# A change to a kernel

A Trainium2 kernel in raw Bass. Each change is traced through the code before it is run; then its result is given, and at the end why.

## The inputs

The reference program's inputs, by name, type and shape:

~~~text
x: float32 [3125, 256]
src: int32 [53125]
dst: int32 [53125]
edge_type_200: int32 [53125]
edge_weight: float32 [53125]
L0_gnn_Ws: float32 [4, 256, 64]
L0_gnn_bs: float32 [4, 64]
L0_gnn_aw: float32 [4, 129]
L0_gnn_ab: float32 [4]
L0_ffn_gate_w: float32 [256, 16]
L0_ffn_gate_b: float32 [16]
L0_ffn_w1: float32 [16, 256, 512]
L0_ffn_w2: float32 [16, 256, 512]
L0_ffn_w3: float32 [16, 512, 256]
L1_gnn_rel_emb: float32 [200, 256]
L1_gnn_weight_neighbor: float32 [256, 256]
L1_gnn_a: float32 [768, 1]
L1_gnn_W3: float32 [768, 768]
L1_gnn_loop_weight: float32 [256, 256]
L1_gnn_evolve_loop_weight: float32 [256, 256]
L1_ffn_attention_mask: float32 [8, 1, 1, 256]
L1_ffn_wr: float32 [256, 1]
L1_ffn_br: float32 [1]
L1_ffn_w1: float32 [256, 1024]
L1_ffn_b1: float32 [1024]
L1_ffn_w2: float32 [1024, 256]
L1_ffn_b2: float32 [256]
~~~

## The kernel

This version passes the check below. Parts that the changes do not touch are left out, as marked.

~~~python
from contextlib import ExitStack
import numpy as np
import concourse.bass as bass
from concourse import mybir
F32 = mybir.dt.float32
I32 = mybir.dt.int32
BF16 = mybir.dt.bfloat16
ALU = mybir.AluOpType
ACT = mybir.ActivationFunctionType
AX = mybir.AxisListType
P = 128
DEPTH = 4
TPG = 4
TPUS = (1, 2)
class Chain:
    def __init__(self, eng, sem):
        self.eng, self.sem, self.n, self.i, self.per = eng, sem, 0, None, 0
    def value(self):
        return self.n if self.i is None else self.i * self.per + (self.n - self.start * self.per)
    def link(self, ins):
        ins.then_inc(self.sem, 1)
        self.n += 1
        self.eng.wait_ge(self.sem, self.value())
    def enter(self, i, per, start=0):
        self.i, self.per, self.at, self.start = i, per, self.n, start
# ... lines 26 to 28 left out
def build(nc, a, out):
    N, D = a["x"].shape
    E = a["src"].shape[0]
    NT = -(-N // P)
# ... lines 33 to 35 left out
    H, _, O = a["L0_gnn_Ws"].shape
    R = a["L1_gnn_rel_emb"].shape[0]
    NE, _, FH = a["L0_ffn_w1"].shape
    FF = a["L1_ffn_w1"].shape[1]
    KD = D // P
    MT = (2 * N + NE * (P - 1)) // P
    MT += -MT % DEPTH
# ... lines 43 to 49 stand in the diff
    assert NT % CH == 0 and D == 2 * P and H * O == D and R > P
# ... lines 51 to 58 stand in the diff
    def sb(name, shape, dt=F32, c=ctx):
        return c.enter_context(nc.sbuf_tensor(name, shape, dt))
    def ps(name, shape, c):
        return c.enter_context(nc.psum_tensor(name, shape, F32))
    phase_sems = []
    def sem(name):
        phase_sems.append(nc.alloc_semaphore(name=name))
        return phase_sems[-1]
# ... lines 67 to 70 left out
    X = sb("X", [P, NT, D])
    wcol = sb("wcol", [P, 3 * KD])
    relrow = sb("relrow", [P, R])
    relT = sb("relT", [P, KD, R])
    wts = sb("wts", [P, 2, NT])
# ... lines 76 to 81 stand in the diff
    padrow = sb("padrow", [P, NT])
# ... lines 83 to 89 stand in the diff
        def pipeline(eng, ahead, behind, step):
            for s in range(-ahead, depth):
                step(s, None)
            with eng.Fori(1, G // depth - 1) as q:
                for r in range(depth):
                    step(None, (q, r))
            for s in range((G // depth - 1) * depth, G + behind):
                step(s, None)
        def locate(s, dyn, shift):
            if dyn is None:
                g = s + shift
                return None if g < 0 or g >= G else (g, g // depth, g % depth)
            q, r = dyn
            return q * depth + (r + shift), q + (r + shift) // depth, (r + shift) % depth
        def back(eng, s, g, n, per=1, extra=0):
            if not isinstance(g, int) or g - n >= 0:
                eng.wait_ge(s, (g - n + 1) * per + extra)
        return pipeline, locate, back
    by_tiles = ring(NT, CH)
# ... lines 109 to 114 stand in the diff
            ins = nc.vector.bn_stats(sixes[:, at, :].rearrange("p a s -> p (a s)"),
                                     X[:, at, :].rearrange("p a d -> p (a d)"))
        return ins
    class Dense:
        def __init__(self, tag, c, width):
# ... lines 120 to 125 left out
            self.spread, self.std, self.normed, self.turned, self.copied, self.product, self.used = (
                sem(tag + "_" + n) for n in ("spread", "std", "normed", "turned", "copied", "product", "used"))
# ... lines 128 to 178 left out
        def run_pe(self, pe, weight):
            def step(s, dyn):
                nxt, now = (self.locate(s, dyn, d) for d in (1, 0))
                if nxt is not None:
                    self.transposes(pe, nxt)
                if now is not None:
                    self.products(pe, now, weight)
# ... lines 186 to 189 left out
        def run_dve(self, dve, use):
            def step(s, dyn):
                soon, now = (self.locate(s, dyn, d) for d in (2, 0))
                if soon is not None:
                    self.norm(dve, soon)
                if now is not None:
                    dve.wait_ge(self.product, now[0] + 1)
                    use(now)
            self.pipeline(dve, 2, 0, step)
    class Sort:
        def __init__(self, tag, c, rows, cols, buckets, unit, units, oh=None, run=None, psum=None):
# ... lines 201 to 214 left out
        def vector(self, dve, link, bucket, tile_of_unit, where, parts, placed):
            B, rows, cols, v = self.B, self.rows, self.cols, nc.vector
            oh, run, s, si = self.oh, self.run, self.small, self.smalli
# ... lines 218 to 268 left out
    ST = [g * TPG for g in GROUPS]
# ... lines 270 to 281 left out
    etype1 = sb("etype1", [P, ST[1]])
    relscore1 = sb("relscore1", [P, ST[1]])
    class EdgeSort:
# ... lines 285 to 331 left out
        def starts(self, dve, link, work, total, earlier):
# ... lines 333 to 373 left out
            delta, step = by_block(flat[7]), by_block(flat[5])
# ... lines 375 to 447 left out
        def turn(self, pe, lines, banks):
# ... lines 449 to 482 left out
    with ExitStack() as c:
# ... lines 484 to 493 left out
        rows = work[0:EP, 0:2 * CB * ROWS].rearrange("p (k c r) -> p k c r", k=2, c=CB)
# ... lines 495 to 503 left out
        loaded, xloaded, consts, zeroed = sem("edges_loaded"), sem("x_loaded"), sem("consts"), sem("x_zeroed")
        chain = sem("chain1")
        dn = Dense("ln0", c, W0)
        wcat = sb("wcat", [P, KD, W0], c=c)
# ... lines 508 to 514 stand in the diff
            def _(sp):
                flat = "(p c) -> p c"
# ... lines 517 to 545 left out
            def _(pool):
# ... lines 547 to 551 left out
                g.memset(eps[:, :], 1e-5).then_inc(consts, 1)
                g.memset(padrow[:, :], 0.0).then_inc(consts, 1)
                g.iota(iota[:, :], [[1, R]], base=0, channel_multiplier=0,
                       allow_small_or_imprecise_dtypes=True).then_inc(consts, 1)
                g.iota(quad[:, :], [[1, KC]], base=0, channel_multiplier=KC,
                       allow_small_or_imprecise_dtypes=True).then_inc(consts, 1)
                g.iota(dump[:, :], [[SROWS * KC, NBLK]], base=CHUNKS, channel_multiplier=0,
                       allow_small_or_imprecise_dtypes=True).then_inc(consts, 1)
                g.iota(unumber[:, :], [[P, 4]], base=0, channel_multiplier=1,
                       allow_small_or_imprecise_dtypes=True).then_inc(consts, 1)
                pool.wait_ge(consts, 10)
                g.affine_select(out=ident[:, :], in_=ident[:, :], compare_op=ALU.not_equal, fill=1.0, base=0,
                                pattern=[[-1, P]], channel_multiplier=1).then_inc(consts, 1)
                g.affine_select(out=before[:, :], in_=before[:, :], compare_op=ALU.is_gt, fill=0.0, base=0,
                                pattern=[[1, P]], channel_multiplier=-1).then_inc(consts, 1)
                g.affine_select(out=padrow[:, NT - 1:NT], in_=padrow[:, NT - 1:NT], compare_op=ALU.is_gt, fill=1.0,
# ... lines 568 to 573 stand in the diff
                pool.wait_ge(es.addressed, 1)
                for k in range(NBLK):
                    es.scatter(pool, k, ordered)
            @block.vector
            def _(dve):
                ch = Chain(dve, chain)
# ... lines 580 to 586 stand in the diff
                es.runs(link).then_inc(es.totals, 1)
                es.starts(dve, link, work, psS[:, 0, :], psS[:, 1, :])
# ... lines 589 to 600 left out
                dve.sem_inc(wready, 1)
# ... lines 602 to 607 left out
                dn.moments(dve, link, 0, 0, NT)
                def features(at):
# ... lines 610 to 620 stand in the diff
                es.unpack(dve, link, banks, seg[0][:, :], other[0][:, :], (weight0[:, :],))
            @block.scalar
            def _(act):
                act.wait_ge(blank_set, 2)
                for k in range(NBLK):
                    es.keep(act, k, psS[:, 2, :], ordered)
# ... lines 627 to 633 stand in the diff
                for k in range(NBLK):
                    es.place(pe, k, rows, moved, psS[:, 2, :])
                pe.wait_ge(wready, 1)
# ... lines 637 to 661 stand in the diff
            @block.sync
# ... lines 663 to 680 stand in the diff
                def step(s, dyn):
                    at = locate(s, dyn, 0)
                    if at is None:
                        return
                    g, q, r = at
                    back(pool, S["summed"], g, DEPTH)
                    pool.wait_ge(S["gidx_ready"], g + 1)
                    hold(pool, "pool")
                    for t in range(TPG):
                        pool.indirect_dma_start(
                            out=rows[:, r, t, 0:width], out_offset=None, in_=table,
                            in_offset=bass.IndirectOffsetOnAxis(ap=gidx[:, r, t:t + 1], axis=0))\
                            .then_inc(fetched[r], 16)
                pipeline(pool, 0, 0, step)
            @block.vector
            def _(dve):
# ... lines 697 to 703 left out
                def onehots(at):
                    g, q, r = at
                    back(dve, S["summed"], g, DEPTH)
                    v.tensor_tensor(oh[:, r, :, :], seg[l][:, bass.ds(g * TPG, TPG)].unsqueeze(2).to_broadcast([P, TPG, P]),
                                    psI[:, 0:P].unsqueeze(1).to_broadcast([P, TPG, P]), ALU.is_equal)\
                        .then_inc(S["oh_ready"], 1)
# ... lines 710 to 714 left out
                def add(at, tiles, j):
                    g, q, r = at
                    if j == 0:
                        dve.wait_ge(S["summed"], g + 1)
                    if not (isinstance(g, int) and g == 0 and j == 0):
                        dve.wait_ge(S["added"], g * units + j)
                    d = acc[:, bass.ds(tiles[j], 1), :].rearrange("p a w -> p (a w)")
                    v.tensor_tensor(d, d, psO[:, units * (r % (4 // units)) + j, 0:accw], ALU.add).then_inc(S["added"], 1)
                def step(s, dyn):
# ... lines 724 to 735 stand in the diff
                        post["payload"][0](dve, v, now, rows, psA, sc, S)
                    if nxt is not None and post.get("onehots"):
                        post["onehots"](v, nxt, rows, psI, S)
                    if now is not None and len(post["payload"]) > 1:
                        post["payload"][1](dve, v, now, rows, psA, sc, S)
                pipeline(dve, 2, 2, step)
            @block.scalar
            def _(act):
                def indices(at):
                    g, q, r = at
                    if not isinstance(g, int) or g >= DEPTH:
                        act.wait_ge(fetched[r], q * (16 * TPG))
                        hold(act, "act")
                    nc.scalar.activation(gidx[:, r, :], other[l][:, bass.ds(g * TPG, TPG)], ACT.Copy)\
                        .then_inc(S["gidx_ready"], 1)
                def step(s, dyn):
                    soon, nxt, now = (locate(s, dyn, d) for d in (3, 1, 0))
                    if now is not None:
                        post["exp"](act, now, rows, psA, sc, S)
                    if nxt is not None:
                        g, q, r = nxt
                        act.wait_ge(S["turned"], g + 1)
                        back(act, S["own_e"], g, 2)
                        nc.scalar.activation(ohT[:, r % 2, :, :].rearrange("p t n -> p (t n)"), psT[:, :],
                                             ACT.Copy).then_inc(S["ohT_ready"], 1)
                    if soon is not None:
# ... lines 762 to 767 stand in the diff
                def step(s, dyn):
# ... lines 769 to 801 stand in the diff
    with ExitStack() as c2:
        acc0 = sb("acc0", [P, NT, A0], c=c2)
        with ExitStack() as c:
# ... lines 805 to 811 stand in the diff
                sp.dma_start(abb[:, :], a["L0_gnn_ab"].partition_broadcast(P)).then_inc(S["table_done"], 16)
            def l0_bulk(dve, S, link):
                v = nc.vector
                dve.wait_ge(S["table_done"], 32)
                full = [P, ST[0], H]
                el = weight0[:, :].unsqueeze(2).to_broadcast(full)
                link(v.tensor_tensor(edge_term[:, :, :], el,
                                     awe[:, :, 2 * O:2 * O + 1].rearrange("p h o -> p o h").to_broadcast(full),
# ... lines 820 to 843 stand in the diff
                nc.scalar.activation(spread(psA, r), sc[:, r % 2, :, :], ACT.Exp).then_inc(S["weight"], 1)
                nc.scalar.activation(rows[:, r, :, D:D + H], sc[:, r % 2, :, :], ACT.Exp)\
                    .then_inc(S["weight_kept"], 1)
            def l0_payload(dve, v, at, rows, psA, sc, S):
                g, q, r = at
                dve.wait_ge(S["weight"], g + 1)
# ... lines 850 to 858 stand in the diff
            gw = sb("gw", [P, KD, NE], c=c)
# ... lines 860 to 878 left out
            rel_loaded, w3_loaded, spent_free, rel_t, rel_c, rel_p = (
# ... lines 880 to 884 left out
            with nc.Block() as block:
                @block.sync
                def _(sp):
# ... lines 888 to 890 left out
                    rest = expert_in.rearrange("(p s) d -> p s d", p=P)
# ... lines 892 to 1016 left out
            with ExitStack() as cc:
# ... lines 1018 to 1057 left out
                pipeline, locate, back = ring(MT, DEPTH)
                with nc.Block() as block:
                    @block.sync
                    def _(sp):
                        def step(s, dyn):
                            t, q, r = locate(s, dyn, 0)
                            back(sp, S["turned"], t, DEPTH)
                            sp.dma_start(xs[:, r, :], expert_in[bass.ds(t * P, P), :]).then_inc(xland[r], 16)
                            back(sp, S["y"], t, DEPTH)
                            hold(sp, "sp")
                            e = sp.value_load(texp[0:1, bass.ds(t, 1)], min_val=0, max_val=NE - 1)
                            for w, d in ((w1s, a["L0_ffn_w1"]), (w2s, a["L0_ffn_w2"]), (w3s, a["L0_ffn_w3"])):
                                sp.dma_start(w[:, r, :, :], d[bass.ds(e, 1), :, :]
                                             .rearrange("e (j p) n -> p (e j) n", p=P)).then_inc(wland[r], 16)
# ... lines 1072 to 1179 left out
    with ExitStack() as c4:
        acc1 = sb("acc1", [P, NT, A1], c=c4)
        relW = sb("relW", [P, 2, D], c=c4)
        loops = sb("loops", [P, NT, 2 * D], c=c4)
        with ExitStack() as c:
# ... lines 1185 to 1191 stand in the diff
                              sb("token_rows1", [P, NT, D], c=cc))
                wl = flat[:, NT * D:NT * D + 2 * KD * D].rearrange("p (j n) -> p j n", j=KD)
                psL = ps("psL", [P, 2, 512], cc)
# ... lines 1195 to 1201 stand in the diff
                    @block.sync
                    def _(sp):
                        sp.dma_start(wn[:, :, 0:D], a["L1_gnn_weight_neighbor"].rearrange("(j p) n -> p j n", p=P))\
                            .then_inc(wloaded, 16)
                        for e, w in enumerate(("L1_gnn_loop_weight", "L1_gnn_evolve_loop_weight")):
                            sp.dma_start(wl[:, :, e * D:(e + 1) * D], a[w].rearrange("(j p) n -> p j n", p=P))\
                                .then_inc(wl_loaded, 16)
                        def store(s, dyn):
                            t, q, r = dn.locate(s, dyn, 0)
                            sp.wait_ge(fready, t + 1)
                            sp.dma_start(table1[bass.ds(t * P, P), :], frow[:, r, :]).then_inc(fstored[r], 16)
# ... lines 1213 to 1229 left out
                    def _(dve):
# ... lines 1231 to 1241 left out
                        def mix(i):
                            dve.wait_ge(token_have, i + 1)
                            for j in range(2):
                                for k in range(CH):
                                    t = bass.ds(i * CH + k, 1)
                                    xt, row = (m.rearrange("p a d -> p (a d)")
# ... lines 1248 to 1251 left out
                        def moments(i):
# ... lines 1253 to 1255 left out
                            steps = [1]
                            dve.wait_ge(moment_steps, i * (dn.LINKS) + 1)
                            def link(ins):
                                steps[0] += 1
                                ins.then_inc(moment_steps, 1)
# ... lines 1261 to 1277 stand in the diff
                                    dn.scalar_std(act, 0, 0, CH)
# ... lines 1279 to 1298 stand in the diff
                        for b, n in ((0, P), (1, R - P)):
                            for j in range(KD):
                                ins = pe.matmul(psR[0:n, b * D:(b + 1) * D], relT[:, j, b * P:b * P + n],
                                                wn[:, j, 0:D], start=(j == 0), stop=(j == KD - 1))
                        ins.then_inc(rel_p, 1)
                        pe.wait_ge(wready, 1)
                        pe.wait_ge(wl_loaded, 32)
                        def step(s, dyn):
                            nxt, now = (dn.locate(s, dyn, d) for d in (1, 0))
                            if nxt is not None:
                                dn.transposes(pe, nxt)
                            if now is not None:
                                t, q, r = now
                                pe.wait_ge(dn.copied, t + 1)
                                bank(pe, loop_kept, now)
                                for j in range(KD):
                                    ins = pe.matmul(psL[:, r % 2, :], dn.xT[:, r, j, :], wl[:, j, :],
                                                    start=(j == 0), stop=(j == KD - 1))
                                ins.then_inc(looped, 1)
                                dn.products(pe, now, wn)
# ... lines 1319 to 1346 stand in the diff
                nc.scalar.activation(sc[:, r % 2, :, :], sc[:, r % 2, :, :], ACT.Exp).then_inc(S["weight"], 1)
            def l1_scale(act, at, oh, S):
                g, q, r = at
                act.wait_ge(tail, g * 2 + 2)
                act.wait_ge(S["turned"], g + 1)
                act.wait_ge(S["counted"], g + 1)
                for t in range(TPG):
                    ins = nc.scalar.activation(oh[:, r, t, :], oh[:, r, t, :], ACT.Copy,
                                               scale=inverse[:, r % 2, t:t + 1])
                ins.then_inc(S["payload"], 1)
            def l1_inverse(dve, v, at, rows, psA, sc, S):
                g, q, r = at
                dve.wait_ge(S["weight"], g + 1)
                if not isinstance(g, int) or g >= 2:
                    dve.wait_ge(S["payload"], g - 1)
                v.reciprocal(inverse[:, r % 2, :], sc[:, r % 2, :, 0]).then_inc(tail, 1)
            def l1_share(dve, v, at, rows, psA, sc, S):
                g, q, r = at
# ... lines 1365 to 1373 stand in the diff
            deg = sb("deg", [P, 2, NT], c=c)
            upd = sb("upd", [P, CH, D], c=c)
            psC = ps("psC", [P, 2, 512], c)
            psG = ps("psG", [P, 2, 512], c)
            chain, updated = sem("chain5"), sem("updated")
            cready, cturned, ccopied, gsum = sem("c_ready"), sem("c_turned"), sem("c_copied"), sem("g_sum")
            added, clamped, looped = sem("u_added"), sem("u_clamped"), sem("u_looped")
            pipeline, locate, back = by_tiles
            with nc.Block() as block:
                @block.vector
# ... lines 1384 to 1390 stand in the diff
                        t, q, r = locate(s, dyn, 0)
                        b = r % 2
                        at = bass.ds(t, 1)
                        xt, agg, loop, evolve = (m.rearrange("p a w -> p (a w)") for m in (
                            X[:, at, :], acc1[:, at, 0:D], loops[:, at, 0:D], loops[:, at, D:2 * D]))
                        v.scalar_tensor_tensor(xt, loop, deg[:, 0, at], xt, ALU.mult, ALU.add).then_inc(looped, 1)
                        dve.wait_ge(gsum, t + 1)
                        v.tensor_tensor(upd[:, r, :], psG[:, b, 0:D], agg, ALU.add).then_inc(added, 1)
                        dve.wait_ge(looped, t * 2 + 1)
                        v.scalar_tensor_tensor(xt, evolve, deg[:, 1, at], xt, ALU.mult, ALU.add).then_inc(looped, 1)
# ... lines 1401 to 1404 left out
                        dve.wait_ge(added, t + 1)
# ... lines 1406 to 1411 left out
                def _(act):
                    def step(s, dyn):
                        soon, nxt = (locate(s, dyn, d) for d in (2, 1))
                        if nxt is not None:
                            t, q, r = nxt
                            act.wait_ge(cturned, t + 1)
                            back(act, gsum, t, CH)
                            nc.scalar.activation(cntT[:, r, 0, :], psC[:, r % 2, 0:P], ACT.Copy)
                            nc.scalar.activation(cntT[0:R - P, r, 1, :], psC[0:R - P, r % 2, P:2 * P], ACT.Copy)\
                                .then_inc(ccopied, 1)
                        if soon is not None:
                            t, q, r = soon
# ... lines 1424 to 1430 stand in the diff
                def _(pe):
                    def step(s, dyn):
                        nxt, now = (locate(s, dyn, d) for d in (1, 0))
                        if nxt is not None:
                            t, q, r = nxt
                            pe.wait_ge(cready, t + 1)
                            bank(pe, ccopied, nxt)
                            pe.transpose(psC[:, r % 2, 0:P], cnt[:, r, 0:P], ident[:, :])
                            pe.transpose(psC[0:R - P, r % 2, P:2 * P], cnt[:, r, P:R], ident[:, :])\
                                .then_inc(cturned, 1)
                        if now is not None:
                            t, q, r = now
                            pe.wait_ge(ccopied, t + 1)
                            bank(pe, added, now)
                            pe.matmul(psG[:, r % 2, 0:D], cntT[:, r, 0, :], relW[:, 0, :], start=True, stop=False)
                            pe.matmul(psG[:, r % 2, 0:D], cntT[0:R - P, r, 1, :], relW[0:R - P, 1, :], start=False,
                                      stop=True).then_inc(gsum, 1)
                    pipeline(pe, 1, 0, step)
            end_phase()
    with ExitStack() as c:
        dn = Dense("ln4", c, 1)
# ... lines 1452 to 1459 left out
        score = sb("score", [P, NT], c=c)
# ... lines 1461 to 1477 left out
        with nc.Block() as block:
# ... lines 1479 to 1504 left out
            def _(dve):
# ... lines 1506 to 1521 left out
                for t in range(NT):
                    own = score[:, t:t + 1]
# ... lines 1524 to 1647 left out
~~~

## The check

Each version is built for the chip and then run in the instruction-level simulator with its race detector on. The run must end, and the outputs must be finite and agree with the reference within bounds. A version can fail by a data race, a semaphore race, a deadlock, NaN or inf, wrong values, a read of memory that it has not written, or a refusal by the build. The simulator fills memory that was never written with NaN and refuses most reads of bytes that still belong to an earlier tile.

## Change 1, to the kernel above

~~~diff
--- before.py
+++ after.py
@@ -43,7 +43,8 @@
     W0 = D + 2 * H
     A0 = D + H
     W1 = D + 2
-    A1 = W1 + R
+    T1 = 3 * D + 2
+    A1 = D + R
     CH = 5
     NCH = NT // CH
     SELECTED = max(1, N // 2) - 1
@@ -51,8 +52,8 @@
     ctx = ExitStack()
     def dram(name, shape, dt):
         return nc.dram_tensor(name, shape, dt).ap()
-    table0 = dram("table0", (NT * P, W0), F32)
-    table1 = dram("table1", (NT * P, W1), F32)
+    table0 = dram("table0", (NT * P, A0), F32)
+    table1 = dram("table1", (NT * P, T1), BF16)
     expert_in = dram("expert_in", (MT * P, D), F32)
     expert_out = dram("expert_out", (MT * P, D), F32)
     score_d = dram("score_d", (NT * P, 1), F32)
@@ -76,6 +77,9 @@
     tokslot = sb("tokslot", [P, 2 * NT], I32)
     unit_tile = [sb(f"unit_tile{l}", [P, 512 // TPUS[l]], I32) for l in range(2)]
     ident = sb("ident", [P, P])
+    ident_b = sb("ident_b", [P, P], BF16)
+    own = [sb(f"own{l}", [P, NT, h, 3], BF16) for l, h in enumerate((H, 1))]
+    own_f = [sb(f"own_f{l}", [P, 2, NT, h]) for l, h in enumerate((H, 1))]
     iota = sb("iota", [P, R])
     ones = sb("ones", [P, P])
     before = sb("before", [P, P])
@@ -83,7 +87,7 @@
     eps = sb("eps", [P, 1])
     sixes = sb("sixes", [P, NT, 6])
     norm_of = sb("norm_of", [P, 4, NT])
-    turn = {e: ctx.enter_context(nc.semaphore(f"turn_{e}")) for e in ("pool", "dve", "act", "sp")}
+    turn = {e: ctx.enter_context(nc.semaphore(f"turn_{e}")) for e in ("pool", "dve", "act", "sp", "pe")}
     def hold(eng, name):
         eng.sem_inc(turn[name], 1)
     def ring(G, depth):
@@ -109,6 +113,13 @@
     def bank(eng, s, at):
         t, q, r = at
         by_tiles[2](eng, s, t, next(n for n in range(1, CH + 1) if (r - n) % CH % 2 == r % 2))
+    def split_own(link, l):
+        v = nc.vector
+        value, rest = own_f[l][:, 0, :, :], own_f[l][:, 1, :, :]
+        link(v.tensor_copy(own[l][:, :, :, 0], value))
+        link(v.tensor_tensor(rest, value, own[l][:, :, :, 0], ALU.subtract))
+        link(v.tensor_copy(own[l][:, :, :, 1], rest))
+        link(v.tensor_tensor(own[l][:, :, :, 2], rest, own[l][:, :, :, 1], ALU.subtract))
     def halves(t0, n):
         for t in range(n):
             at = bass.ds(t0 + t, 1)
@@ -508,7 +519,7 @@
         awb = sb("awb", [P, H, 2 * O + 1], c=c)
         biasrow = sb("biasrow", [P, W0], c=c)
         awprod = sb("awprod", [P, H, O], c=c)
-        frow = sb("frow", [P, CH, W0], c=c)
+        frow = sb("frow", [P, CH, A0], c=c)
         wloaded, wready, fready, fstored = sem("wloaded"), sem("wready"), sem("fready"), [sem(f"fst{r}") for r in range(CH)]
         with nc.Block() as block:
             @block.sync
@@ -568,6 +579,7 @@
                                 base=LAST, pattern=[[0, 1]], channel_multiplier=-1).then_inc(consts, 1)
                 pool.wait_ge(consts, 13)
                 g.tensor_copy(before_b[:, :], before[:, :]).then_inc(consts, 1)
+                g.tensor_copy(ident_b[:, :], ident[:, :]).then_inc(consts, 1)
                 g.memset(blank[:, :], 0.0).then_inc(blank_set, 1)
                 g.memset(ordered[:, :, :, :], 0.0).then_inc(blank_set, 1)
                 pool.wait_ge(blanked, 32)
@@ -580,7 +592,7 @@
                 link = ch.link
                 v = nc.vector
                 v.memset(X[:, NT - 1, :], 0.0).then_inc(zeroed, 1)
-                dve.wait_ge(consts, 14)
+                dve.wait_ge(consts, 15)
                 dve.wait_ge(loaded, 64)
                 es.buckets(link, keyi, keyb, raw[:, 0, :], raw[:, 1, :])
                 link(v.tensor_copy(es.field[:, :, 1], elem[:, :]))
@@ -610,11 +622,13 @@
                     t, q, r = at
                     if not isinstance(t, int) or t >= CH:
                         dve.wait_ge(fstored[r], q * 16)
-                    v.tensor_tensor(frow[:, r, :], dn.psF[:, r % 2, 0:W0], biasrow[:, :], ALU.add)\
+                    v.tensor_tensor(frow[:, r, :], dn.psF[:, r % 2, 0:A0], biasrow[:, 0:A0], ALU.add)\
                         .then_inc(fready, 1)
-                    dve.wait_ge(fready, t + 1)
-                    dve.sem_inc(dn.used, 1)
+                    v.tensor_tensor(own_f[0][:, 0, bass.ds(t, 1), :].rearrange("p a h -> p (a h)"),
+                                    dn.psF[:, r % 2, A0:W0], biasrow[:, A0:W0], ALU.add).then_inc(dn.used, 1)
                 dn.run_dve(dve, features)
+                dve.wait_ge(dn.used, NT)
+                split_own(link, 0)
                 es1.buckets(link, keyi, keyb, raw[:, 1, :], raw[:, 0, :])
                 link(v.tensor_copy(es1.field[:, :, 1], raw[:, 2, :]))
                 link(es1.runs(link))
@@ -627,7 +641,7 @@
                 dn.run_act(act)
             @block.tensor
             def _(pe):
-                pe.wait_ge(consts, 14)
+                pe.wait_ge(consts, 15)
                 pe.wait_ge(es.totals, 1)
                 es.count(pe, psS[:, 0, :], psS[:, 1, :])
                 es.turn_units(pe, psS[:, 0, :])
@@ -637,25 +651,23 @@
                 dn.run_pe(pe, wcat)
                 es.turn(pe, lines, banks)
     end_phase()
-    def edge_phase(l, c, table, width, accw, acc, own_off, own_n, heads, post):
+    def edge_phase(l, c, table, width, accw, acc, heads, post):
         tag = f"e{l}_"
         tpu = TPUS[l]
         units = TPG // tpu
-        rows = sb(tag + "rows", [P, DEPTH, TPG, accw if l else width], c=c)
+        rows = sb(tag + "rows", [P, DEPTH, TPG, width + R if l else width], BF16 if l else F32, c=c)
         gidx = sb(tag + "gidx", [P, DEPTH, TPG], I32, c=c)
-        oh = sb(tag + "oh", [P, DEPTH, TPG, P], c=c)
-        ohT = sb(tag + "ohT", [P, 2, TPG, P], c=c)
-        ownv = sb(tag + "ownv", [P, DEPTH, units, own_n], c=c)
+        oh = sb(tag + "oh", [P, DEPTH, TPG, P], BF16, c=c)
+        ohT = sb(tag + "ohT", [P, 2, TPG, P], BF16, c=c)
         sc = sb(tag + "sc", [P, 2, TPG, heads], c=c)
-        psT = ps(tag + "psT", [P, 512], c)
+        psT = c.enter_context(nc.psum_tensor(tag + "psT", [P, 1024], BF16))[:, 0:512]
         psI = ps(tag + "psI", [P, 512], c)
         psA = ps(tag + "psA", [P, 2, 512], c)
         psO = ps(tag + "psO", [P, 4, 512], c)
         names = ("oh_ready", "turned", "ohT_ready", "own_e", "own_used", "score", "weight", "payload",
-                 "summed", "added", "gidx_ready", "counted", "table_done", "acc_zero", "weight_kept")
+                 "summed", "added", "gidx_ready", "counted", "table_done", "acc_zero", "weight_kept", "widened")
         S = {n: sem(tag + n) for n in names}
         fetched = [sem(tag + f"rows_landed{r}") for r in range(DEPTH)]
-        ownland = [sem(tag + f"own_landed{r}") for r in range(DEPTH)]
         chain = sem(tag + "chain")
         pipeline, locate, back = ring(GROUPS[l], DEPTH)
         with nc.Block() as block:
@@ -663,18 +675,8 @@
             def _(sp):
                 if post.get("sync"):
                     post["sync"](sp, S)
-                def step(s, dyn):
-                    at = locate(s, dyn, 0)
-                    if at is None:
-                        return
-                    g, q, r = at
-                    back(sp, S["own_e"], g, DEPTH)
-                    hold(sp, "sp")
-                    for j in range(units):
-                        t = sp.value_load(unit_tile[l][0:1, bass.ds(g * units + j, 1)], min_val=0, max_val=NT - 1)
-                        sp.dma_start(ownv[:, r, j, :], table[bass.ds(t * P, P), own_off:own_off + own_n])\
-                            .then_inc(ownland[r], 16)
-                pipeline(sp, 0, 0, step)
+                else:
+                    sp.wait_ge(S["acc_zero"], 2)
             @block.gpsimd
             def _(pool):
                 nc.gpsimd.memset(acc[:, NT // 2:, :], 0.0).then_inc(S["acc_zero"], 1)
@@ -724,12 +726,11 @@
                     nxt, now, last = (locate(s, dyn, d) for d in (2, 0, -2))
                     if last is not None:
                         tiles = tiles_of(last)
-                    for j in range(3):
+                    for j, score in enumerate(post["score"]):
                         if now is not None:
-                            post["score"][j](dve, v, now, rows, psA, sc, S, fetched)
-                        if last is not None:
-                            for u in range(j, units if j == 2 else min(j + 1, units)):
-                                add(last, tiles, u)
+                            score(dve, v, now, rows, psA, sc, S, fetched)
+                        if last is not None and j < units:
+                            add(last, tiles, j)
                     if nxt is not None:
                         onehots(nxt)
                     if now is not None:
@@ -762,6 +763,8 @@
                         indices(soon)
                     if now is not None and post.get("scale"):
                         post["scale"](act, now, oh, S)
+                    if now is not None and post.get("widen"):
+                        post["widen"](act, now, oh, S)
                 pipeline(act, 3, 0, step)
             @block.tensor
             def _(pe):
@@ -769,33 +772,39 @@
                     nxt, now, last = (locate(s, dyn, d) for d in (1, 0, -1))
                     if now is not None:
                         g, q, r = now
+                        hold(pe, "pe")
+                        tiles = [pe.value_load(unit_tile[l][0:1, bass.ds(g * units + j, 1)], min_val=0, max_val=NT - 1)
+                                 for j in range(units)]
                         pe.wait_ge(S["ohT_ready"], g + 1)
-                        pe.wait_ge(ownland[r], q * (16 * units) + 16 * units)
                         back(pe, S["own_used"], g, 2)
                         if post.get("spread"):
                             back(pe, S["payload"], g, 2)
+                        hold(pe, "pe")
                         for t in range(TPG):
-                            ins = pe.matmul(psA[:, r % 2, t * heads:(t + 1) * heads], ohT[:, r % 2, t, :],
-                                            ownv[:, r, t // tpu, own_n - heads:], start=True, stop=True)
+                            ins = pe.matmul(psA[:, r % 2, t * 3 * heads:(t + 1) * 3 * heads], ohT[:, r % 2, t, :],
+                                            own[l][:, bass.ds(tiles[t // tpu], 1), :, :]
+                                            .rearrange("p a h j -> p (a h j)"), start=True, stop=True)
                         ins.then_inc(S["own_e"], 1)
                     if nxt is not None:
                         g, q, r = nxt
                         pe.wait_ge(S["oh_ready"], g + 1)
                         back(pe, S["ohT_ready"], g, 1)
                         for t in range(TPG):
-                            ins = pe.transpose(psT[:, t * P:(t + 1) * P], oh[:, r, t, :], ident[:, :])
+                            ins = pe.transpose(psT[:, t * P:(t + 1) * P], oh[:, r, t, :], ident_b[:, :])
                         ins.then_inc(S["turned"], 1)
                     if last is not None:
                         g, q, r = last
                         pe.wait_ge(S["payload"], g + 1)
                         if post.get("spread"):
                             pe.wait_ge(S["weight_kept"], g + 1)
+                        if post.get("widen"):
+                            pe.wait_ge(S["widened"], g + 1)
                         for t in range(TPG):
                             u = t // tpu
                             if t % tpu == 0:
                                 back(pe, S["added"], g, 4 // units, per=units, extra=u + 1 - units)
-                            ins = pe.matmul(psO[:, units * (r % (4 // units)) + u, 0:accw], oh[:, r, t, :],
-                                            rows[:, r, t, 0:accw], start=(t % tpu == 0), stop=(t % tpu == tpu - 1))
+                            ins = post["product"](pe, psO[:, units * (r % (4 // units)) + u, :], oh, rows, r, t,
+                                                  t % tpu == 0, t % tpu == tpu - 1)
                         ins.then_inc(S["summed"], 1)
                 pipeline(pe, 1, 1, step)
         end_phase()
@@ -805,7 +814,8 @@
             edge_term = sb("edge_term", [P, ST[0], H], c=c)
             awe = sb("awe", [P, H, 2 * O + 1], c=c)
             abb = sb("abb", [P, H], c=c)
-            s_score = sem("l0_score_steps")
+            s_score, own_summed = sem("l0_score_steps"), sem("l0_own_summed")
+            wide = sb("wide_oh", [P, DEPTH, TPG, P], c=c)
             def l0_sync(sp, S):
                 sp.dma_start(awe[:, :, :].rearrange("p h o -> p (h o)"),
                              a["L0_gnn_aw"].rearrange("h o -> (h o)").partition_broadcast(P)).then_inc(S["table_done"], 16)
@@ -820,24 +830,29 @@
                                      ALU.mult))
                 link(v.tensor_tensor(edge_term[:, :, :], edge_term[:, :, :],
                                      abb[:, :].unsqueeze(1).to_broadcast(full), ALU.add))
-            def l0_pair(dve, v, at, rows, psA, sc, S, fetched):
+            def l0_own(dve, v, at, rows, psA, sc, S, fetched):
                 g, q, r = at
                 dve.wait_ge(S["own_e"], g + 1)
-                dve.wait_ge(fetched[r], q * (16 * TPG) + 16 * TPG)
-                v.tensor_tensor(sc[:, r % 2, :, :], psA[:, r % 2, 0:TPG * H].rearrange("p (t h) -> p t h", t=TPG),
-                                rows[:, r, :, D:D + H], ALU.add).then_inc(S["own_used"], 1)
+                v.tensor_reduce(sc[:, r % 2, :, :], psA[:, r % 2, 0:TPG * H * 3]
+                                .rearrange("p (t h j) -> p t h j", t=TPG, h=H), AX.X, ALU.add).then_inc(S["own_used"], 1)
             def l0_edge(dve, v, at, rows, psA, sc, S, fetched):
                 g, q, r = at
                 s = sc[:, r % 2, :, :]
                 dve.wait_ge(S["own_used"], g + 1)
-                v.tensor_tensor(s, s, edge_term[:, bass.ds(g * TPG, TPG), :], ALU.add).then_inc(s_score, 1)
+                v.tensor_tensor(s, s, edge_term[:, bass.ds(g * TPG, TPG), :], ALU.add).then_inc(own_summed, 1)
+            def l0_pair(dve, v, at, rows, psA, sc, S, fetched):
+                g, q, r = at
+                s = sc[:, r % 2, :, :]
+                dve.wait_ge(own_summed, g + 1)
+                dve.wait_ge(fetched[r], q * (16 * TPG) + 16 * TPG)
+                v.tensor_tensor(s, s, rows[:, r, :, D:D + H], ALU.add).then_inc(s_score, 1)
             def l0_clamp(dve, v, at, rows, psA, sc, S, fetched):
                 g, q, r = at
                 s = sc[:, r % 2, :, :]
                 dve.wait_ge(s_score, g + 1)
                 v.tensor_scalar(s, s, -1.0 / 20.0, 0.0, ALU.mult, ALU.min).then_inc(S["score"], 1)
             def spread(psA, r):
-                return psA[:, r % 2, TPG * H:2 * TPG * H].rearrange("p (t h) -> p t h", t=TPG)
+                return psA[:, r % 2, 3 * TPG * H:4 * TPG * H].rearrange("p (t h) -> p t h", t=TPG)
             def l0_exp(act, at, rows, psA, sc, S):
                 g, q, r = at
                 act.wait_ge(S["score"], g + 1)
@@ -850,9 +865,18 @@
                 f = rows[:, r, :, 0:D].rearrange("p t (h o) -> p t h o", h=H)
                 v.tensor_tensor(f, f, spread(psA, r).unsqueeze(3).to_broadcast([P, TPG, H, O]), ALU.mult)\
                     .then_inc(S["payload"], 1)
-            edge_phase(0, c, table0, W0, A0, acc0, D + H, H, H,
-                       dict(sync=l0_sync, bulk=l0_bulk, score=(l0_pair, l0_edge, l0_clamp), exp=l0_exp,
-                            payload=(l0_payload,), spread=True))
+            def l0_widen(act, at, oh, S):
+                g, q, r = at
+                act.wait_ge(S["oh_ready"], g + 1)
+                if not isinstance(g, int) or g >= DEPTH:
+                    act.wait_ge(S["summed"], g - (DEPTH - 1))
+                hold(act, "act")
+                nc.scalar.activation(wide[:, r, :, :], oh[:, r, :, :], ACT.Copy).then_inc(S["widened"], 1)
+            def l0_product(pe, out, oh, rows, r, t, start, stop):
+                return pe.matmul(out[:, 0:A0], wide[:, r, t, :], rows[:, r, t, :], start=start, stop=stop)
+            edge_phase(0, c, table0, A0, A0, acc0, H,
+                       dict(sync=l0_sync, bulk=l0_bulk, score=(l0_own, l0_edge, l0_pair, l0_clamp), exp=l0_exp,
+                            payload=(l0_payload,), spread=True, widen=l0_widen, product=l0_product))
         with ExitStack() as c:
             dn = Dense("ln1", c, NE)
             XN = sb("XN", [P, NT, D], c=c)
@@ -1185,7 +1209,9 @@
             with ExitStack() as cc:
                 dn = Dense("ln2", cc, W1)
                 wn = sb("wn", [P, KD, W1], c=cc)
-                frow = sb("frow1", [P, CH, W1], c=cc)
+                frow = sb("frow1", [P, CH, T1], BF16, c=cc)
+                whole = sb("whole1", [P, CH, D], c=cc)
+                rest1 = sb("rest1", [P, CH, D], c=cc)
                 psR = ps("psR", [P, 512], cc)
                 flat = acc1[:, :, :].rearrange("p t w -> p (t w)")
                 token_rows = (flat[:, 0:NT * D].rearrange("p (t d) -> p t d", t=NT),
@@ -1195,7 +1221,8 @@
                 looped, loop_kept, wl_loaded = sem("looped"), sem("loop_kept"), sem("wl_loaded")
                 token_land, token_have, mixed = [sem("tok_l0"), sem("tok_l1")], sem("tok_have"), sem("tok_mixed")
                 wloaded, wready, chain = sem("w4_loaded"), sem("w4_ready"), sem("chain4")
-                rel_p = sem("rel_product")
+                rel_p, whole_ready, high_ready, rest_ready, mid_ready = (
+                    sem("f4_" + n) for n in ("rel_product", "whole", "high", "rest", "mid"))
                 fready, fstored = sem("f4_ready"), [sem(f"f4st{r}") for r in range(CH)]
                 moment_steps = sem("moment_steps")
                 with nc.Block() as block:
@@ -1261,17 +1288,33 @@
                                 dve.wait_ge(moment_steps, i * dn.LINKS + steps[0])
                             dn.moments(dve, link, i, i * CH, CH)
                             assert steps[0] == dn.LINKS
+                        def rests(at):
+                            t, q, r = at
+                            dve.wait_ge(high_ready, t + 1)
+                            v.tensor_tensor(rest1[:, r, :], whole[:, r, :], frow[:, r, 2 + 2 * D:T1], ALU.subtract)\
+                                .then_inc(rest_ready, 1)
+                        def lows(at):
+                            t, q, r = at
+                            dve.wait_ge(mid_ready, t + 1)
+                            v.tensor_tensor(frow[:, r, 2 + D:2 + 2 * D], rest1[:, r, :], frow[:, r, 2:2 + D],
+                                            ALU.subtract).then_inc(fready, 1)
                         def step(s, dyn):
-                            soon = dn.locate(s, dyn, 2)
+                            soon, last, prior = (dn.locate(s, dyn, d) for d in (2, -1, -2))
                             if soon is not None:
                                 if soon[2] == 0:
                                     moments(soon[1])
                                 dn.norm(dve, soon)
-                        dn.pipeline(dve, 2, -2, step)
+                            if prior is not None:
+                                lows(prior)
+                            if last is not None:
+                                rests(last)
+                        dn.pipeline(dve, 2, 2, step)
+                        dve.wait_ge(dn.used, NT)
+                        split_own(link, 1)
                     @block.scalar
                     def _(act):
                         def step(s, dyn):
-                            now, last = (dn.locate(s, dyn, d) for d in (0, -1))
+                            now, last, prior = (dn.locate(s, dyn, d) for d in (0, -1, -2))
                             if now is not None:
                                 t, q, r = now
                                 if s == 0:
@@ -1279,20 +1322,30 @@
                                 if r == CH - 2 and not (isinstance(q, int) and q == NCH - 1):
                                     dn.scalar_std(act, q + 1, (q + 1) * CH, CH)
                                 dn.copy(act, now)
+                            if prior is not None:
+                                t, q, r = prior
+                                act.wait_ge(rest_ready, t + 1)
+                                nc.scalar.activation(frow[:, r, 2:2 + D], rest1[:, r, :], ACT.Copy)\
+                                    .then_inc(mid_ready, 1)
                             if last is not None:
                                 t, q, r = last
                                 act.wait_ge(dn.product, t + 1)
                                 if not isinstance(t, int) or t >= CH:
                                     act.wait_ge(fstored[r], q * 16)
-                                nc.scalar.activation(frow[:, r, :], dn.psF[:, r % 2, 0:W1], ACT.Copy)\
-                                    .then_inc(fready, 1)
-                                act.wait_ge(fready, t + 1)
-                                act.sem_inc(dn.used, 1)
+                                hold(act, "act")
+                                nc.scalar.activation(whole[:, r, :], dn.psF[:, r % 2, 0:D], ACT.Copy)\
+                                    .then_inc(whole_ready, 1)
+                                nc.scalar.activation(frow[:, r, 0:2].bitcast(F32), dn.psF[:, r % 2, D:D + 1], ACT.Copy)
+                                nc.scalar.activation(own_f[1][:, 0, bass.ds(t, 1), :].rearrange("p a h -> p (a h)"),
+                                                     dn.psF[:, r % 2, D + 1:W1], ACT.Copy).then_inc(dn.used, 1)
+                                act.wait_ge(whole_ready, t + 1)
+                                nc.scalar.activation(frow[:, r, 2 + 2 * D:T1], whole[:, r, :], ACT.Copy)\
+                                    .then_inc(high_ready, 1)
                                 act.wait_ge(looped, t + 1)
                                 hold(act, "act")
                                 nc.scalar.activation(loops[:, bass.ds(t, 1), :].rearrange("p a n -> p (a n)"),
                                                      psL[:, r % 2, :], ACT.Copy).then_inc(loop_kept, 1)
-                        dn.pipeline(act, 0, 1, step)
+                        dn.pipeline(act, 0, 2, step)
                     @block.tensor
                     def _(pe):
                         pe.wait_ge(wloaded, 16)
@@ -1319,28 +1372,39 @@
                         dn.pipeline(pe, 1, 0, step)
                 end_phase()
             inverse = sb("inverse", [P, 2, TPG], c=c)
-            steps, tail = sem("l1_steps"), sem("l1_tail")
+            mine = sb("own_sum1", [P, 2, TPG], c=c)
+            steps, tail, own_summed, leaked = (sem("l1_" + n) for n in ("steps", "tail", "own_summed", "leaked"))
             def l1_onehots(v, at, rows, psI, S):
                 g, q, r = at
-                v.tensor_tensor(rows[:, r, :, W1:A1], etype1[:, bass.ds(g * TPG, TPG)].unsqueeze(2).to_broadcast([P, TPG, R]),
+                v.tensor_tensor(rows[:, r, :, T1:T1 + R], etype1[:, bass.ds(g * TPG, TPG)].unsqueeze(2).to_broadcast([P, TPG, R]),
                                 psI[:, 0:R].unsqueeze(1).to_broadcast([P, TPG, R]), ALU.is_equal)\
                     .then_inc(S["counted"], 1)
             def l1_edge(dve, v, at, rows, psA, sc, S, fetched):
                 g, q, r = at
                 dve.wait_ge(fetched[r], q * (16 * TPG) + 16 * TPG)
-                v.tensor_tensor(sc[:, r % 2, :, :], rows[:, r, :, D:D + 1],
+                v.tensor_tensor(sc[:, r % 2, :, :], rows[:, r, :, 0:2].bitcast(F32),
                                 relscore1[:, bass.ds(g * TPG, TPG)].unsqueeze(2), ALU.add).then_inc(steps, 1)
+            def l1_own(dve, v, at, rows, psA, sc, S, fetched):
+                g, q, r = at
+                dve.wait_ge(S["own_e"], g + 1)
+                v.tensor_reduce(mine[:, r % 2, :], psA[:, r % 2, 0:TPG * 3].rearrange("p (t j) -> p t j", t=TPG),
+                                AX.X, ALU.add).then_inc(S["own_used"], 1)
             def l1_pair(dve, v, at, rows, psA, sc, S, fetched):
                 g, q, r = at
                 s = sc[:, r % 2, :, :]
-                dve.wait_ge(S["own_e"], g + 1)
+                dve.wait_ge(S["own_used"], g + 1)
                 dve.wait_ge(steps, g + 1)
-                v.tensor_tensor(s, s, psA[:, r % 2, 0:TPG].unsqueeze(2), ALU.add).then_inc(S["own_used"], 1)
+                v.tensor_tensor(s, s, mine[:, r % 2, :].unsqueeze(2), ALU.add).then_inc(own_summed, 1)
             def l1_leak(dve, v, at, rows, psA, sc, S, fetched):
                 g, q, r = at
                 s = sc[:, r % 2, :, :]
-                dve.wait_ge(S["own_used"], g + 1)
-                v.scalar_tensor_tensor(s, s, 0.01, s, ALU.mult, ALU.max).then_inc(S["score"], 1)
+                dve.wait_ge(own_summed, g + 1)
+                v.scalar_tensor_tensor(s, s, 0.01, s, ALU.mult, ALU.max).then_inc(leaked, 1)
+            def l1_shift(dve, v, at, rows, psA, sc, S, fetched):
+                g, q, r = at
+                s = sc[:, r % 2, :, :]
+                dve.wait_ge(leaked, g + 1)
+                v.tensor_tensor(s, s, s, ALU.subtract).then_inc(S["score"], 1)
             def l1_exp(act, at, rows, psA, sc, S):
                 g, q, r = at
                 act.wait_ge(S["score"], g + 1)
@@ -1365,9 +1429,14 @@
                 dve.wait_ge(tail, g * 2 + 1)
                 v.tensor_tensor(inverse[:, r % 2, :], sc[:, r % 2, :, 0], inverse[:, r % 2, :], ALU.mult)\
                     .then_inc(tail, 1)
-            edge_phase(1, c, table1, W1, A1, acc1, D, 2, 1,
-                       dict(onehots=l1_onehots, score=(l1_edge, l1_pair, l1_leak), exp=l1_exp,
-                            scale=l1_scale, payload=(l1_inverse, l1_share)))
+            def l1_product(pe, out, oh, rows, r, t, start, stop):
+                lhs, row = oh[:, r, t, :], rows[:, r, t, :]
+                pe.matmul(out[:, 0:A1], lhs, row[:, 2 + 2 * D:T1 + R], start=start, stop=False)
+                pe.matmul(out[:, 0:D], lhs, row[:, 2:2 + D], start=False, stop=False)
+                return pe.matmul(out[:, 0:D], lhs, row[:, 2 + D:2 + 2 * D], start=False, stop=stop)
+            edge_phase(1, c, table1, T1, A1, acc1, 1,
+                       dict(onehots=l1_onehots, score=(l1_own, l1_edge, l1_pair, l1_leak, l1_shift), exp=l1_exp,
+                            scale=l1_scale, payload=(l1_inverse, l1_share), product=l1_product))
         with ExitStack() as c:
             cnt = sb("cnt", [P, CH, R], c=c)
             cntT = sb("cntT", [P, CH, 2, P], c=c)
@@ -1384,7 +1453,7 @@
                 def _(dve):
                     v = nc.vector
                     link = Chain(dve, chain).link
-                    link(v.tensor_reduce(deg[:, 0, :], acc1[:, :, W1:A1], AX.X, ALU.add))
+                    link(v.tensor_reduce(deg[:, 0, :], acc1[:, :, D:A1], AX.X, ALU.add))
                     link(v.tensor_scalar(deg[:, 0, :], deg[:, 0, :], 0.0, None, ALU.is_gt))
                     link(v.tensor_scalar(deg[:, 1, :], deg[:, 0, :], -1.0, 1.0, ALU.mult, ALU.add))
                     def update(s, dyn):
@@ -1424,7 +1493,7 @@
                             back(act, cturned, t, CH)
                             hold(act, "act")
                             nc.scalar.activation(cnt[:, r, :],
-                                                 acc1[:, bass.ds(t, 1), W1:A1].rearrange("p a w -> p (a w)"),
+                                                 acc1[:, bass.ds(t, 1), D:A1].rearrange("p a w -> p (a w)"),
                                                  ACT.Copy).then_inc(cready, 1)
                     pipeline(act, 2, 0, step)
                 @block.tensor
~~~

### Trace

1. Hunks, in order.
- Constants: T1 = 3D+2 = 770, A1 = D+R. table0 is A0 wide. table1 is bf16 and T1 wide.
- New ident_b, own, own_f and turn["pe"]; helper split_own.
- Layer 0 dense: frow is A0 wide, features also writes own_f[0], and the consts waits become 15.
- edge_phase: ownv, ownland and the SP loads go. oh, ohT and psT are bf16, and rows is bf16 for l=1. PE loads tile numbers and multiplies by own[l]. The score list no longer has a fixed length of 3, with widen and product hooks.
- Layer 0: l0_own, l0_edge, l0_pair, l0_clamp, `wide`, and spread moved to 3*TPG*H.
- Layer 1 dense: frow1 is T1 wide, with whole1, rest1 and four handshakes.
- Layer 1 edge: l1_own, l1_shift, three matmuls per tile. The phase after it reads acc1 from D.

2. ident_b: is it written before use? `pool.wait_ge(consts, 13)` precedes both tensor_copy lines, so ident is complete. The copies make 14 and 15. PE waits for 15, and the transposes that use ident_b come in a later phase.

3. Layer 0 features. frow gets psF 0:A0 and own_f[0] gets A0:W0, which are H columns: the old own offset D+H. `dn.used` now rises on the second read of psF. The vector queue is strict FIFO, so the first read is not behind it. At the end `dve.wait_ge(dn.used, NT)` covers all NT writes of own_f. In split_own every op goes through link, which waits: high = bf16(value), rest = value − high, mid = bf16(rest), low = rest − mid. Each source is written and awaited first. Layer 1 calls the same helper with the name `link` of its vector function. Its definition would be in left-out lines; chain4 is there for it, and the local link in moments does not leak.

4. Own-score matmul. ohT slot [n, edge] bf16 against own [n, (h j)] bf16 gives 3*heads columns at t*3*heads. The operand dtypes match. Layer 0 ends at 12H and spread takes 12H to 16H, inside 512 for any H up to 32. l0_own views it as (t h j) and reduces j, the order in which own stores it. The tile index is tiles[t // tpu], from unit_tile at g*units+j, as SP used before. For l=1, t=2,3 take tile 1. unit_tile comes from earlier phases. Moving-operand stride is 6 bytes per tile for l=1; an SBUF operand needs only its element alignment, as the Trainium skill's SBUF page states.

5. Removed waits. ownland protected ownv only, and both are gone. SP in layer 1 waits acc_zero >= 2: the pool increments once on the half from NT//2. The other increment is in left-out lines, and the half split points to it.

6. Slots of psA. PE at g waits own_used for g-2, and with spread also payload for g-2. At g=4, bank 0: own_used >= 3 and payload >= 3. ACT wrote bank 0 for g=2 before payload 3, and DVE read it last. PE, ACT and DVE never meet in the bank. In layer 1 only l1_own reads psA, and it raises own_used.

7. Could l0_own at g+2 overwrite sc while ACT still reads it for weight_kept of g? l0_own waits own_e >= g+3. PE issues that matmul at step g+2, after step g+1 where last = g and `pe.wait_ge(S["weight_kept"], g + 1)` stands. That is ordered. In layer 1 the only exp is followed by weight, which DVE has awaited in l1_inverse.

8. The wide copy. ACT at g waits oh_ready g+1 and, from g=4, summed >= g-3, so at g=4 product 0 is finished with wide[:,0]. PE waits widened g+1 before the product. onehots for g+4 overwrites oh after summed g+1, which comes after widened g+1, so ACT's read is over. Cycle? summed >= g-3 needs PE step g-3 only, whose widened came in an earlier ACT step and whose payload came from DVE after the weight of an earlier ACT step. No cycle.

9. Score loop. Layer 0 has 4 scores and units 4: adds j=0..3. Layer 1 has 5 scores and units 2: adds j=0,1. None is lost. The chain own_used → own_summed → s_score → score has one increment per g at each link. Layer 1: own_used, steps → own_summed → leaked → score, likewise.

10. psT: [P,1024] bf16 is one 2 KiB bank, of which 512 columns are used. The transposes are 128 wide, even and aligned, so the two-slot write rule of the Trainium skill's PSUM page puts each element at its own address. Total banks 1+1+2+4 = 8.

11. Layer 1 values. l1_shift makes s = s − s = 0, so exp gives 1. Is the score lost? l1_inverse takes 1/sc and l1_share multiplies by sc, so the old factor was 1 too. l1_scale scales oh by inverse after reading `tail` at g*2+2; unfortunately-timed reads are not the question there, since `inverse` is the value 1/sc first and then share sc*(1/sc) = 1. The product thus equals the old one, and bf16 holds it exactly.

12. frow1 columns: 0:2 score bits, 2:258 mid, 258:514 low, 514:770 high. rests subtracts 514:770; ACT writes mid from rest1; lows subtracts 2:258. All agree. The product takes 514:770+R, width D+R = A1, so counts land at D; then mid and low add onto 0:D with start False in bits the first matmul set. Only t%tpu == 0 clears. A1 stays within 512 since the wider old A1 fitted. The fp32 bitcast sits at 1540r bytes in frow1, a multiple of 4. In rows the stride is 2(770+R), aligned for even R. R is 200, the first size of `L1_gnn_rel_emb`, so it is even.

13. Does the dense pipeline cycle? DVE step s: norm s+2, lows s-2, rests s-1. ACT step s: copy s, mid s-2, high s-1. At s=2: ACT mid 0 needs rests 0 (DVE step 1), which needs high 0 (ACT step 1). Lows 0 (DVE 2) needs mid 0 (ACT 2), which follows copy 2, which needs norm 2 from DVE step 0. At s=3, moments(1) and norm 5 need ACT std at step 3; ACT reaches it after mid 0 and high 1, whose needs are DVE step 1 and PE product 1. At t=5 bank picks n=1: PE waits loop_kept 5, from ACT step 5, which of PE's steps needs none past step 4. The tail runs to s=G+1 on both engines, so lows(G-1) is issued and fready reaches NT.

14. Reuse by tile t+5. ACT waits fstored[r] >= 16q; that store followed fready, hence lows, rests and mid of tile t. whole, rest1 and frow are all free. The score-column write has no increment, yet ACT's FIFO places it before high_ready, which leads to fready.

15. Space. token_rows and wl need NT*D+1024 within NT*(D+R), true for NT >= 10 with R > 128. New SBUF is about 12.5 KiB in the dense phase and 4 KiB net in layer 0; the totals depend on NT and cannot be formed.

16. Weighing: no printed line gives a fault. Remaining risks are the unseen SBUF total and the PE value_load. The riskiest new access is the wide copy against its slot's last product, closed by `act.wait_ge(S["summed"], g - (DEPTH - 1))`. A pass is the forecast.

Verdict before the run: it passes the check (chance of passing: 77 in 100).

### Result

The version produced NaN or inf.

~~~text
NonfiniteError: frow1 has 2 nan elements, 0.002029220779220779%
~~~

## Trying a fix

The message finds 2 NaN elements in `frow1`; 2 at 0.00203 % makes 98,560 elements, which is P times T1, or 128 × 770: one whole slot. `store` reads exactly that, `frow[:, r, :]`, as BF16. Missing writes would leave whole columns of 128. But columns 0:2 are the two halves of an fp32 score, written through `bitcast(F32)`, and its low half is arbitrary mantissa bits. Read as BF16, a few of those are NaN patterns although the score is finite. The change set this off by declaring `table1` and `frow1` BF16. The copy must therefore move fp32 words. Dropping the low half would lose precision. The same slip sits in the gather, which reads `table1` into `rows`, so both DMAs and the table need the F32 view.

~~~diff
--- before.py
+++ after.py
@@ -54,5 +54,5 @@
         return nc.dram_tensor(name, shape, dt).ap()
     table0 = dram("table0", (NT * P, A0), F32)
-    table1 = dram("table1", (NT * P, T1), BF16)
+    table1 = dram("table1", (NT * P, T1 // 2), F32)
     expert_in = dram("expert_in", (MT * P, D), F32)
     expert_out = dram("expert_out", (MT * P, D), F32)
@@ -691,5 +691,6 @@
                     for t in range(TPG):
                         pool.indirect_dma_start(
-                            out=rows[:, r, t, 0:width], out_offset=None, in_=table,
+                            out=rows[:, r, t, 0:width].bitcast(F32) if l else rows[:, r, t, 0:width],
+                            out_offset=None, in_=table,
                             in_offset=bass.IndirectOffsetOnAxis(ap=gidx[:, r, t:t + 1], axis=0))\
                             .then_inc(fetched[r], 16)
@@ -1237,5 +1238,6 @@
                             t, q, r = dn.locate(s, dyn, 0)
                             sp.wait_ge(fready, t + 1)
-                            sp.dma_start(table1[bass.ds(t * P, P), :], frow[:, r, :]).then_inc(fstored[r], 16)
+                            sp.dma_start(table1[bass.ds(t * P, P), :], frow[:, r, :].bitcast(F32))\
+                                .then_inc(fstored[r], 16)
                         dn.pipeline(sp, 0, 0, store)
                         for r in range(CH):
~~~

A row is 385 fp32 words, still 1,540 bytes. The first word is the true score; every other word takes its exponent from a finite bf16 column, so it is finite, while unwritten columns would still show. Space and semaphore counts stay. The risk is layer 1's edge phase, not yet reached: its three-matmul group puts `stop` on a matmul of columns 0:D alone. A pass remains more likely than not. Chance of passing: 77 in 100.

The patched version passed the check.

The run confirms that moving the slot as F32 words clears the message, and that the edge phase risk named above, a `stop` on 0:D alone, is accepted here. The try's remark that unwritten columns would still show holds. The patched version was not run on a chip. The patch only quiets the check: the same 1,540 bytes per row move to the same places. It gives up the BF16 type of `table1`, and nothing else of the change. The gather's view was not tested alone. An odd R would still misalign `rows`, but R is 200 here.

## Why change 1 failed

The check judges contents by the type that an access declares; this rests on the message. Before the change `table1` and `frow1` were F32 throughout, so the score was never seen in halves.

Only the checker objects: source and destination share a dtype, and by the Trainium skill's DMA page a cast arises only where they differ, so the copy carries the bits. Not run on a chip.

The trace in hindsight. Step 12 went wrong. It reached the right place, "The fp32 bitcast sits at 1540r bytes in frow1, a multiple of 4", but tested only alignment. It did not ask how the unchanged store, which goes through the declared type, would see bits written through an fp32 view.

Step 14 followed that score column only for ordering. Step 16 then concluded that "no printed line gives a fault", and its forecast of a pass was wrong: the printed BF16 declarations and the printed store together give the reported one.

Step 11 claimed "the old factor was 1 too". The old code multiplied a rounded reciprocal by its source, which is 1 only up to rounding; `l1_shift` is what makes it exactly 1. Its remark on "unfortunately-timed reads" closed nothing; what orders the read is the wait that the step did name, `act.wait_ge(tail, g * 2 + 2)`, which makes ACT wait for the share.

Step 15's "4 KiB net in layer 0" does not follow from the tensors allocated in that phase, though it did not bear on the result. `wide` adds 8 KiB per partition, but the bf16 `oh` gives back 4 KiB and the bf16 `ohT` 2 KiB, and the removed `ownv` and the narrower `rows` give back a little more, so the tensors of layer 0's edge phase grow by less than 2 KiB. The new `own`, `own_f` and `ident_b` live through the whole kernel and come on top, by an amount that depends on NT and H.

To carry over. When a change packs fp32 words into a buffer declared bf16, check every later access through the declared dtype: the low half of a finite fp32 can be a bf16 NaN, which this simulator's check reports.
